# A change to a kernel

A Trainium2 kernel in Tile for eight cores. Each change is traced through the code before it is run; then its result is given, and at the end why.

## The inputs

From the reference program:

~~~python
kernel_name = 'mk_adj_preln_d1_adj_r2_a7cd4d'
_drawn_inputs = setup_float32
def setup_float32(seed: int=0):
    np.random.seed(seed)
    _w = jnp.asarray
    def _rec_inputs():
        import jax
        import jax.numpy as jnp
        _gk = jax.random.key(0)
        x = -9.806e-05 + 1 * jax.random.normal(jax.random.fold_in(_gk, 1), (8192, 128), jnp.float32)
        _a = jax.random.bernoulli(jax.random.fold_in(_gk, 2), 0.000488281, (8192, 8192))
        _a = jnp.logical_or(_a, jnp.eye(8192, dtype=bool))
        _af = _a.astype(jnp.float32)
        adj = _af
        return (x, adj)
    x, adj = _rec_inputs()
    def _L0_gnn_setup():
        import jax, jax.numpy as jnp
        import numpy as np
        N, F_IN, HEADS, F_OUT = (2048, 128, 4, 32)
        DENSITY = 0.05
        key = jax.random.key(0)
        k_x, k_adj, k_w, k_as, k_ad, k_b = jax.random.split(key, 6)
        x = jax.random.normal(k_x, (N, F_IN), dtype=jnp.float32)
        adj = (jax.random.uniform(k_adj, (N, N)) < DENSITY).astype(jnp.float32)
        adj = jnp.maximum(adj, jnp.eye(N, dtype=jnp.float32))
        weight = jax.random.normal(k_w, (HEADS * F_OUT, F_IN), dtype=jnp.float32) * 0.1
        att_src = jax.random.normal(k_as, (1, HEADS, F_OUT), dtype=jnp.float32) * 0.1
        att_dst = jax.random.normal(k_ad, (1, HEADS, F_OUT), dtype=jnp.float32) * 0.1
        bias = jax.random.normal(k_b, (HEADS * F_OUT,), dtype=jnp.float32) * 0.1
        return {'x': x, 'adj_matrix': adj, 'weight': weight, 'att_src': att_src, 'att_dst': att_dst, 'bias': bias}
    _L0_gnn_all = _L0_gnn_setup()
    _L0_gnn_in = {k: v for k, v in _L0_gnn_all.items() if k in ('weight', 'att_src', 'att_dst', 'bias')}
    del _L0_gnn_all
    return {'x': x, 'adj': adj, 'L0_gnn_weight': _L0_gnn_in['weight'], 'L0_gnn_att_src': _L0_gnn_in['att_src'], 'L0_gnn_att_dst': _L0_gnn_in['att_dst'], 'L0_gnn_bias': _L0_gnn_in['bias']}
def setup_float32(seed=0):
    import zlib
    import numpy as np
    out = dict(_drawn_inputs(seed))
    spreads = {}
    factors = {}
    for name, (base, spread) in spreads.items():
        noise = np.random.default_rng([zlib.crc32(name.encode()), seed]).standard_normal(out[name].shape)
        drawn = base * np.exp(spread * noise) if base else spread * noise
        out[name] = jnp.asarray(drawn.astype(out[name].dtype))
    for name, factor in factors.items():
        out[name] = (out[name] * factor).astype(out[name].dtype)
    return out
def setup_inputs():
    return {k: jnp.asarray(v).astype(jnp.bfloat16) for k, v in setup_float32(0).items()}
~~~

## The kernel

This version passes the check below.

~~~python
import numpy as np
from concourse import mybir
import concourse.bass as bass
from concourse.libnrt import PhysicalAddress
from concourse.replica_groups import logical_to_physical_core_id
from concourse.kernels.custom_comms.operand import get_peer_info
AX = ("core_a", "core_b", "hbm")
BF = mybir.dt.bfloat16
F32 = mybir.dt.float32
U32 = mybir.dt.uint32
I32 = mybir.dt.int32
OP = mybir.AluOpType
ACT = mybir.ActivationFunctionType
AXX = mybir.AxisListType.X
GROUPS = [list(range(8))]
NO = 13
BASE = 128
SLOT = 44 * 24
def input_shard_spec():
    return {"x": (AX, None), "adj": (None, AX)}
def _bf16_bits(a):
    u = np.ascontiguousarray(a, np.float32).view(np.uint32)
    return (u >> 16).astype(np.uint16)
def _constants():
    p = np.arange(128)
    B = np.zeros((128, 8, 44), np.float32)
    for t in range(8):
        B[p, t, p // 3] = 2.0 ** (8 * (p % 3) + t + 1)
    B[:, :, 43] = -1.0
    ident = np.eye(128, dtype=np.float32)
    upper = (p[:, None] < p[None, :]).astype(np.float32)
    incl = (p[:, None] <= p[None, :]).astype(np.float32)
    itb = np.broadcast_to(np.arange(256, dtype=np.float32), (128, 256))
    mask4 = (p[:, None] // 32 == np.arange(4)[None, :]).astype(np.float32)
    b16 = np.concatenate([_bf16_bits(a.reshape(128, -1)) for a in (B, ident, upper, incl, itb, mask4)], 1)
    f32 = np.concatenate([
        p[:, None].astype(np.float32) + 0 * np.zeros((128, 2)),
        p[:, None] + 128.0 * np.array([0, 1, 0, 1])[None, :],
        np.broadcast_to(np.repeat(24.0 * 88 * np.arange(4), 8), (128, 32)),
        np.broadcast_to(np.arange(NO, dtype=np.float32), (128, NO)),
        np.broadcast_to(np.array([0.5, NO + 0.5, 256.5, 128.5]), (128, 4)),
        np.zeros((128, 1)),
    ], 1).astype(np.float32)
    return np.concatenate([np.ascontiguousarray(b16).view(np.float32), f32], 1)
def kernel(tc, ins, outs):
    nc = tc.nc
    x, adj, out = ins["x"], ins["adj"], outs[0]
    W = ins["L0_gnn_weight"]
    asrc, adst, bias = ins["L0_gnn_att_src"], ins["L0_gnn_att_dst"], ins["L0_gnn_bias"]
    V, S, G, T = nc.vector, nc.scalar, nc.gpsimd, nc.tensor
    table = nc.dram_tensor("table", [BASE + 8 * SLOT, 68], F32)
    carr = _constants()
    cdram = nc.inline_tensor(carr)
    NC_ = carr.shape[1]
    with tc.manual_schedule(), tc.sbuf_pool(name="k", bufs=1) as kp, tc.sbuf_pool(name="adjp", bufs=5) as ap_, \
            tc.sbuf_pool(name="adj0", bufs=3) as ap0, \
            tc.sbuf_pool(name="wk", bufs=2) as wk, \
            tc.psum_pool(name="pw", bufs=2) as pw, tc.psum_pool(name="pz", bufs=2) as pz, \
            tc.psum_pool(name="pm", bufs=1) as pm:
        xt = kp.tile([128, 4, 2, 128], BF, name="xt")
        nc.sync.dma_start(out=xt[:], in_=x[:, :].rearrange("(c p b) f -> p c b f", p=128, b=2))
        wt = kp.tile([128, 128], BF, name="wt")
        S.dma_start(out=wt[:], in_=W[:, :])
        att = kp.tile([128, 2], BF, name="att")
        with nc.allow_non_contiguous_dma(reason="small"):
            G.dma_start(out=att[:, 0:1], in_=asrc[:, :, :].rearrange("a h f -> (h f) a"))
            G.dma_start(out=att[:, 1:2], in_=adst[:, :, :].rearrange("a h f -> (h f) a"))
        cst = kp.tile([128, NC_], F32, name="cst")
        nc.sync.dma_start(out=cst[:], in_=cdram[:, :])
        bia = kp.tile([128, 128], BF, name="bia")
        S.dma_start(out=bia[:], in_=bias[:].partition_broadcast(128))
        cb = cst[:].bitcast(BF)
        o = 0
        def take(n):
            nonlocal o
            o += n
            return cb[:, o - n:o]
        B = take(352).rearrange("p (t w) -> p t w", t=8)
        ident, upper, incl, itb, mask4 = take(128), take(128), take(128), take(256), take(4)
        o //= 2
        ip = cst[:, o:o + 1]
        ipe = cst[:, o + 2:o + 6]
        qoff = cst[:, o + 6:o + 38]
        itn = cst[:, o + 38:o + 38 + NO]
        lim = cst[:, o + 38 + NO:o + 42 + NO]
        eps = kp.tile([128, 1], F32, name="eps")
        V.memset(eps[:], 1e-5)
        warm = kp.tile([128, 1], F32, name="warm")
        S.activation(out=warm[:], in_=eps[:], func=ACT.Sqrt)
        null = kp.tile([1, 68], F32, name="null")
        G.memset(null[:, 0:64], 0.0)
        G.memset(null[:, 64:68], -1e30)
        nc.sync.dma_start(out=table[0:1, :], in_=null[:])
        f8 = kp.tile([128, 64], F32, name="f8")
        G.memset(f8[:], 0.0)
        G.memset(f8[:, 0:64:9], -1.0)
        flag = kp.tile([128, 8], F32, name="flag")
        gpid = G.partition_id()
        G.tensor_copy(out=flag[:], in_=f8[:, bass.ds(gpid * 8, 8)])
        every = kp.tile([128, 8, 1024], BF, name="every")
        G.memset(every[:].rearrange("p a b -> p (a b)").bitcast(F32), 0.0)
        zf = every[:].rearrange("p a b -> p (a b)").bitcast(F32)
        S.dma_start(out=table[1:BASE, :], in_=zf[0:BASE - 1, 0:68])
        S.dma_start(out=table[BASE:, :].rearrange("(r q) f -> r q f", r=8)[:, 1024:SLOT, :].rearrange(
            "r q f -> r (q f)"), in_=zf[0:8, 0:(SLOT - 1024) * 68])
        st = kp.tile([128, 8, 6], F32, name="st")
        mv = kp.tile([128, 8, 2], F32, name="mv")
        for t in range(8):
            V.bn_stats(out=st[:, t, :], in_=xt[:, t // 2, t % 2, :])
        for t in range(8):
            V.bn_aggr(out=mv[:, t, :], in_=st[:, t, :])
        rstd = kp.tile([128, 8], F32, name="rstd")
        S.activation(out=rstd[:], in_=mv[:, :, 1], func=ACT.Sqrt, bias=eps[:], scale=1.0)
        V.reciprocal(out=rstd[:], in_=rstd[:])
        nm = kp.tile([128, 8], F32, name="nm")
        V.scalar_tensor_tensor(out=nm[:], in0=mv[:, :, 0], scalar=-1.0, in1=rstd[:], op0=OP.mult, op1=OP.mult)
        attf = kp.tile([128, 2], F32, name="attf")
        V.tensor_copy(out=attf[:], in_=att[:])
        A8 = kp.tile([128, 8], BF, name="A8")
        V.tensor_scalar(out=A8[:, 0:4], in0=mask4, scalar1=attf[:, 0:1], scalar2=None, op0=OP.mult)
        V.tensor_scalar(out=A8[:, 4:8], in0=mask4, scalar1=attf[:, 1:2], scalar2=None, op0=OP.mult)
        wx = kp.tile([128, 136], BF, name="wx")
        pt0 = pm.tile([128, 512], BF, name="m0")
        T.transpose(pt0[:, 0:128], wt[:], ident)
        V.tensor_copy(out=wx[:, 0:128], in_=pt0[:, 0:128])
        pv0 = pm.tile([128, 408], F32, name="m1")
        T.matmul(pv0[:, 0:8], wt[:], A8[:], start=True, stop=True)
        V.tensor_copy(out=wx[:, 128:136], in_=pv0[:, 0:8])
        own = kp.tile([128, 8, 68], F32, name="own")
        ownb = own[:].bitcast(BF)
        dloc = kp.tile([128, 8, 4], F32, name="dloc")
        y = kp.tile([128, 8, 128], BF, name="y")
        hT = kp.tile([128, 8, 128], BF, name="hT")
        for t in range(8):
            xs = xt[:, t // 2, t % 2, :]
            if t % 2 == 0:
                V.tensor_scalar(out=y[:, t, :], in0=xs, scalar1=mv[:, t, 0:1], scalar2=rstd[:, t:t + 1],
                                op0=OP.subtract, op1=OP.mult)
            else:
                S.activation(out=y[:, t, :], in_=xs, func=ACT.Identity, bias=nm[:, t:t + 1], scale=rstd[:, t:t + 1])
        for u in range(2):
            pt = pz.tile([128, 512], BF, name="Z")
            for t in range(4):
                T.transpose(pt[:, 128 * t:128 * t + 128], y[:, 4 * u + t, :], ident)
            ho = hT[:, 4 * u:4 * u + 4, :].rearrange("p t m -> p (t m)")
            if u == 0:
                S.activation(out=ho, in_=pt[:], func=ACT.Relu)
            else:
                V.tensor_scalar(out=ho, in0=pt[:], scalar1=0.0, scalar2=None, op0=OP.max)
        for u in range(3):
            ts = range(3 * u, min(8, 3 * u + 3))
            pv = (pm.tile([128, 408], F32, name="m1") if u == 2 else pw.tile([128, 408], F32, name=f"Wp{u}"))
            for j, t in enumerate(ts):
                T.matmul(pv[:, 136 * j:136 * j + 136], hT[:, t, :], wx[:], start=True, stop=True)
            n = len(ts)
            pvv = pv[:, 0:136 * n].rearrange("p (t f) -> p t f", t=n)
            S.copy(ownb[:, 3 * u:3 * u + n, 0:128], pvv[:, :, 0:128])
            V.tensor_copy(out=own[:, 3 * u:3 * u + n, 64:68], in_=pvv[:, :, 128:132])
            V.tensor_copy(out=dloc[:, 3 * u:3 * u + n, :], in_=pvv[:, :, 132:136])
        negI = kp.tile([128, 8, 128], BF, name="negI")
        for r in range(8):
            V.tensor_scalar(out=negI[:, r, :], in0=ident, scalar1=flag[:, r:r + 1], scalar2=None, op0=OP.mult)
        res = kp.tile([128, 8, 128], BF, name="res")
        cnt = kp.tile([128, 5, 2], F32, name="cnt")
        nvs = kp.tile([128, 5, 2], F32, name="nvs")
        fall = kp.tile([16, 8, 4], F32, name="fall")
        full = kp.tile([128, 8, 1024], BF, name="full")
        ones = kp.tile([128, 128], BF, name="ones")
        G.memset(ones[:], 1.0)
        oes = kp.tile([128, 5, 4], F32, name="oes")
        tv = table[BASE:, :].rearrange("(r q) f -> r (q f)", r=8)[:, 0:1024 * 68].rearrange(
            "r (p f) -> p r f", p=128)
        with tc.collective(replica_groups=GROUPS, shared_outs=[tv, every[:], fall[:], full[:]], sems=7) as cc:
            inc = cc.remote_dma_broadcast_einops(tv, own[:].rearrange("p t f -> p (t f)"), remote_sem=cc.sems[4],
                                                 repeat="R p f -> S p R f")
            cc.wait_inc(cc.sems[4], inc, acquire=[tv])
            sself = kp.tile([128, 32], F32, name="sself")
            V.tensor_tensor(out=sself[:].rearrange("p (t h) -> p t h", h=4), in0=dloc[:], in1=own[:, :, 64:68],
                            op=OP.add)
            V.scalar_tensor_tensor(out=sself[:], in0=sself[:], scalar=0.2, in1=sself[:], op0=OP.mult, op1=OP.max)
            mself = kp.tile([128, 8, 4, 34], BF, name="mself")
            S.activation(out=mself[:].rearrange("p t h f -> p (t h) f"),
                         in_=sself[:].unsqueeze(2).to_broadcast([128, 32, 34]), func=ACT.Exp)
            V.tensor_tensor(out=mself[:, :, :, 0:32], in0=mself[:, :, :, 0:32],
                            in1=ownb[:, :, 0:128].rearrange("p t (h f) -> p t h f", h=4), op=OP.mult)
            YW = NO + 6
            Y = kp.tile([128, 8, 2, YW], BF, name="Y")
            V.memset(Y[:, :, 1, :], 0.0)
            V.tensor_copy(out=Y[:, :, 0, NO + 1], in_=ip.to_broadcast([128, 8]))
            V.tensor_copy(out=Y[:, :, 0, NO + 2:], in_=dloc[:])
            V.tensor_tensor(out=Y[:, :, 1, NO + 2:], in0=dloc[:], in1=Y[:, :, 0, NO + 2:], op=OP.subtract)
            xb = kp.tile([128, 8, 128], BF, name="xb")
            V.tensor_tensor(out=xb[:], in0=xt[:].rearrange("p c b f -> p (c b) f"),
                            in1=bia[:].unsqueeze(1).to_broadcast([128, 8, 128]), op=OP.add)
            Wps, Zs, held = {}, {}, {}
            def load(c, j):
                rp, rb = divmod(j, 2)
                if c not in Wps:
                    Wps[c] = [pw.tile([128, 8, 44], F32, name=f"Wp{b}") for b in range(2)]
                Wp = Wps[c]
                if c == 3 and j in held:
                    pc = held[j]
                else:
                    pc = (ap0 if c == 0 and j < 3 else ap_).tile([128, 8, 256], BF, name="pc")
                nc.sync.dma_start(
                    out=pc[:],
                    in_=adj[2048 * rp:2048 * (rp + 1), 256 * c:256 * (c + 1)].rearrange(
                        "(q p b) m -> p q b m", p=128, b=2)[:, :, rb, :])
                for b in range(2):
                    for q in range(8):
                        r, a = 2 * rp + q // 4, q % 4
                        T.matmul(Wp[b][:, r, :], pc[:, q, b::2], B[:, 2 * a + rb, :],
                                 start=(rb == 0 and q == 0), stop=False)
                        if rb == 1 and a == 3:
                            T.matmul(Wp[b][:, r, :], negI[:, r, :], B[:, 2 * c + b, :], start=False, stop=(q == 7))
            class Seg:
                def __init__(s, sg, c, quarters, ke, ne):
                    s.sg, s.c, s.qs, s.ke, s.ne = sg, c, quarters, ke, ne
                    s.nq, s.q0 = len(quarters), quarters[0]
                    s.L, s.E = 8 * s.nq, 128 * ne
                    s.id = f"_{s.nq}"
                def t(s, shape, dt, name):
                    return wk.tile(shape, dt, name=name + s.id)
                def top(s, rp):
                    j = rp - s.q0
                    if j == 0:
                        s.V8 = s.t([128, 2, s.L], F32, "V8")
                        s.I8 = s.t([128, 2, s.L], U32, "I8")
                    w = [Wps[s.c][b][:, 2 * rp:2 * rp + 2, :].rearrange("p r w -> p (r w)") for b in range(2)]
                    for b in range(2):
                        V.max(s.V8[:, b, 8 * j:8 * j + 8], w[b])
                    for b in range(2):
                        V.max_index(s.I8[:, b, 8 * j:8 * j + 8], s.V8[:, b, 8 * j:8 * j + 8], w[b])
                def lists(s, fill=()):
                    fill = iter(fill)
                    bubble = lambda: next(fill, lambda: None)()
                    L, q0, ke, ne = s.L, s.q0, s.ke, s.ne
                    V8, I8 = s.V8, s.I8
                    Tk = s.t([128, 3, 2, L], F32, "Tk")
                    If = s.t([128, 2, L], F32, "If")
                    R = s.t([128, 3, 2, L], F32, "R")
                    mask = lambda k: V.tensor_scalar(out=Tk[:, k].bitcast(I32), in0=V8[:].bitcast(I32),
                                                     scalar1=0x7F800000, scalar2=None, op0=OP.bitwise_and)
                    mask(0)
                    V.scalar_tensor_tensor(out=If[:], in0=I8[:], scalar=24.0,
                                           in1=qoff[:, 8 * q0:8 * q0 + L].unsqueeze(1).to_broadcast([128, 2, L]),
                                           op0=OP.mult, op1=OP.add)
                    V.tensor_tensor(out=V8[:], in0=V8[:], in1=Tk[:, 0], op=OP.subtract)
                    mask(1)
                    V.tensor_tensor(out=V8[:], in0=V8[:], in1=Tk[:, 1], op=OP.subtract)
                    bubble()
                    mask(2)
                    bubble()
                    V.scalar_tensor_tensor(out=R[:], in0=Tk[:].bitcast(I32), scalar=2.0 ** -23,
                                           in1=If[:].unsqueeze(1).to_broadcast([128, 3, 2, L]),
                                           op0=OP.mult, op1=OP.add)
                    K16 = s.K16 = s.t([128, 2, 16], F32, "K16")
                    R2 = s.t([128, 2, 3, L], F32, "R2")
                    rb_ = [R[:, :, b, :] for b in range(2)]
                    bubble()
                    Rf = R[:].rearrange("p j b l -> p (j b l)")
                    V.scalar_tensor_tensor(out=Rf, in0=Tk[:].rearrange("p j b l -> p (j b l)"), scalar=0.0,
                                           in1=Rf, op0=OP.is_gt, op1=OP.mult)
                    for b in range(2):
                        V.max(K16[:, b, 0:8], rb_[b])
                    ix = s.ix = s.t([128, 2, ke + ne], U32, "ix")
                    V.tensor_copy(out=ix[:, :, 0:ke], in_=K16[:, :, 0:ke])
                    g = s.g = [s.t([128, 2, n, 68], F32, f"g{i}") for i, n in enumerate((ke, ne))]
                    for b in range(2):
                        for k in range(ke):
                            G.indirect_dma_start(g[0][:, b, k, :], None, table[:, :],
                                                 bass.IndirectOffsetOnAxis(ap=ix[:, b, k:k + 1], axis=0))
                            if s.c == 2 and b * ke + k == 5:
                                held[7] = ap0.tile([128, 8, 256], BF, name="pc")
                                G.memset(held[7][:, 0, 0:1], 0.0)
                    for b in range(2):
                        V.match_replace(R2[:, b], K16[:, b, 0:8], rb_[b], 0.0)
                    for b in range(2):
                        V.max(K16[:, b, 8:16], R2[:, b].rearrange("p j l -> p (j l)"))
                def counts(s):
                    ke, K16 = s.ke, s.K16
                    s.ovb = s.t([128, 2], BF, "ovb")
                    sj = s.t([128, 2, 16], BF, "sj")
                    with nc.allow_low_precision("counts up to 16"):
                        for b in range(2):
                            S.activation(out=sj[:, b, ke:], in_=K16[:, b, ke:], func=ACT.Sign,
                                         accum_out=s.ovb[:, b:b + 1])
                def pack0(s):
                    ke, c = s.ke, s.c
                    po = pm.tile([128, 4], F32, name="m0")
                    T.matmul(po[:, 0:2], upper, s.ovb[:], start=True, stop=True)
                    T.matmul(po[:, 2:4], incl, s.ovb[:], start=True, stop=True)
                    Yc = s.Yc = Y[:, 2 * c:2 * c + 2, :, :]
                    V.tensor_copy(out=Yc[:, :, 0, 0:NO], in_=s.K16[:, :, ke:ke + NO])
                    V.tensor_tensor(out=Yc[:, :, 1, 0:NO], in0=s.K16[:, :, ke:ke + NO], in1=Yc[:, :, 0, 0:NO],
                                    op=OP.subtract)
                    s.po = po
                def pack1(s):
                    E, Yc, po = s.E, s.Yc, s.po
                    Ao = s.Ao = s.t([128, 4, E], BF, "Ao")
                    V.tensor_copy(out=Yc[:, :, 0, NO], in_=po[:, 0:2])
                    V.tensor_copy(out=oes[:, s.sg, :], in_=po[:])
                    obs = s.t([128, 4], F32, "obs")
                    S.activation(out=obs[:, 0:2], in_=po[:, 0:2], func=ACT.Copy, bias=0.5, scale=-1.0)
                    S.activation(out=obs[:, 2:4], in_=po[:, 2:4], func=ACT.Copy, bias=-0.5, scale=1.0)
                    for j in range(4):
                        if j % 2 == 0:
                            V.tensor_scalar(out=Ao[:, j, :], in0=itb[:, 0:E], scalar1=oes[:, s.sg, j:j + 1],
                                            scalar2=(-2.0 if j < 2 else 2.0), op0=OP.is_lt, op1=OP.mult)
                        else:
                            S.activation(out=Ao[:, j, :], in_=itb[:, 0:E], func=ACT.Sign, bias=obs[:, j:j + 1],
                                         scale=(1.0 if j < 2 else -1.0))
                def pack2(s):
                    ke, ne, Ao, Yc = s.ke, s.ne, s.Ao, s.Yc
                    n = 2 * ne
                    py = pm.tile([128, n, YW], F32, name="m1")
                    for b in range(2):
                        for e in range(ne):
                            for k in range(4):
                                T.matmul(py[:, b * ne + e, :], Ao[:, 2 * (k // 2) + b, 128 * e:128 * e + 128],
                                         Yc[:, b, k % 2, :], start=(k == 0), stop=(k == 3))
                    rk = s.t([128, n], F32, "rk")
                    V.scalar_tensor_tensor(out=rk[:].rearrange("p (b e) -> p b e", b=2),
                                           in0=py[:, :, NO].rearrange("p (b e) -> p b e", b=2), scalar=-0.5,
                                           in1=ipe.rearrange("p (b e) -> p b e", b=2)[:, :, 0:ne],
                                           op0=OP.mult, op1=OP.add)
                    kc = s.t([128, n], F32, "kc")
                    for j in range(n):
                        jk = s.t([128, NO], F32, "jk")
                        V.scalar_tensor_tensor(out=jk[:], in0=itn, scalar=rk[:, j:j + 1], in1=py[:, j, 0:NO],
                                               op0=OP.is_equal, op1=OP.mult, accum_out=kc[:, j:j + 1])
                    V.tensor_scalar(out=s.ix[:, :, ke:ke + ne], in0=kc[:].rearrange("p (b e) -> p b e", b=2),
                                    scalar1=0.5, scalar2=None, op0=OP.mult)
                    yv = s.yv = s.t([128, n, 5], F32, "yv")
                    S.activation(out=yv[:], in_=py[:, :, NO + 1:], func=ACT.Copy, scale=0.5)
                    for b in range(2):
                        for e in range(ne):
                            G.indirect_dma_start(s.g[1][:, b, e, :], None, table[:, :],
                                                 bass.IndirectOffsetOnAxis(ap=s.ix[:, b, ke + e:ke + e + 1], axis=0))
                def onehot(s):
                    n, yv = 2 * s.ne, s.yv
                    s.Sm = s.t([128, n, 128], BF, "Sm")
                    Sa = s.t([128, n, 128], BF, "Sa")
                    for j in range(n):
                        S.activation(out=Sa[:, j, :], in_=itb[:, 0:128], func=ACT.Abs, bias=yv[:, j, 0:1], scale=-1.0)
                    S.activation(out=s.Sm[:], in_=Sa[:], func=ACT.Relu, bias=1.0, scale=-1.0)
                def checks(s):
                    q0, nq, sg = s.q0, s.nq, s.sg
                    sk = s.t([128, 16], BF, "sk")
                    for b in range(2):
                        S.activation(out=sk[:], in_=s.K16[:, b, :], func=ACT.Sign, accum_out=nvs[:, sg, b:b + 1])
                        ng = s.t([128, 2 * nq, 44], BF, "ng")
                        S.activation(out=ng[:], in_=Wps[s.c][b][:, 2 * q0:2 * (q0 + nq), :], func=ACT.Relu,
                                     scale=-1.0, accum_out=cnt[:, sg, b:b + 1])
                def scores(s, parts=(0, 1)):
                    for f in s.score_steps(parts):
                        f()
                def score_steps(s, parts=(0, 1)):
                    c, ke, ne, g = s.c, s.ke, s.ne, s.g
                    if 0 in parts:
                        s.C = s.t([128, 2 * (ke + ne), 4], F32, "C")
                    C = s.C
                    Cf = s.span(C, parts).rearrange("p k h -> p (k h)")
                    steps = [
                        lambda: V.tensor_tensor(
                            out=C[:, 0:2 * ke, :].rearrange("p (b k) h -> p b k h", b=2), in0=g[0][:, :, :, 64:68],
                            in1=dloc[:, 2 * c:2 * c + 2, :].unsqueeze(2).to_broadcast([128, 2, ke, 4]), op=OP.add),
                        lambda: V.tensor_tensor(
                            out=C[:, 2 * ke:, :], in0=g[1][:, :, :, 64:68].rearrange("p b k h -> p (b k) h"),
                            in1=s.yv[:, :, 1:5], op=OP.add)]
                    return [steps[i] for i in parts] + [
                        lambda: V.scalar_tensor_tensor(out=Cf, in0=Cf, scalar=0.2, in1=Cf, op0=OP.mult, op1=OP.max)]
                def span(s, t, parts):
                    return t[:, (0 if 0 in parts else 2 * s.ke):(2 * (s.ke + s.ne) if 1 in parts else 2 * s.ke)]
                def weights(s, parts=(0, 1)):
                    if 0 in parts:
                        s.M = s.t([128, 2 * (s.ke + s.ne), 4, 34], BF, "M")
                    C, M = s.span(s.C, parts), s.span(s.M, parts)
                    n = C.shape[1]
                    S.activation(out=M.rearrange("p k h f -> p (k h) f"),
                                 in_=C.rearrange("p k h -> p (k h)").unsqueeze(2).to_broadcast([128, 4 * n, 34]),
                                 func=ACT.Exp)
                def messages(s, parts=(0, 1)):
                    for i in parts:
                        M = s.span(s.M, (i,))
                        gb = s.g[i][:].rearrange("p b k f -> p (b k) f").bitcast(BF)
                        V.tensor_tensor(out=M[:, :, :, 0:32], in0=M[:, :, :, 0:32],
                                        in1=gb[:, :, 0:128].rearrange("p k (h f) -> p k h f", h=4), op=OP.mult)
                def collect(s, first, last, parts=(0, 1)):
                    c, ke, ne, M = s.c, s.ke, s.ne, s.M
                    if first:
                        Zs[c] = pz.tile([128, 2, 136], F32, name="Z")
                    Z = Zs[c]
                    for b in range(2):
                        if first:
                            T.matmul(Z[:, b, :], ident, mself[:, 2 * c + b].rearrange("p h f -> p (h f)"),
                                     start=(b == 0), stop=False)
                    for i in parts:
                        for b in range(2):
                            for k in range((ke, ne)[i]):
                                T.matmul(Z[:, b, :], s.Sm[:, b * ne + k, :] if i else ident,
                                         M[:, (2 * ke + b * ne if i else b * ke) + k].rearrange("p h f -> p (h f)"),
                                         start=False, stop=(last and i == 1 and b == 1 and k == ne - 1))
            def final(c):
                normalize(c, Zs[c][:])
            def normalize(c, Z):
                Zv = Z.rearrange("p b (h f) -> p (b h) f", h=4)
                rd = wk.tile([128, 8], F32, name="rd")
                V.reciprocal(out=rd[:], in_=Zv[:, :, 32])
                zt = wk.tile([128, 8, 32], BF, name="zt")
                V.tensor_tensor(out=zt[:], in0=Zv[:, :, 0:32], in1=rd[:].unsqueeze(2).to_broadcast([128, 8, 32]),
                                op=OP.mult)
                V.tensor_tensor(out=res[:, 2 * c:2 * c + 2, :].rearrange("p b f -> p (b f)"),
                                in0=zt[:].rearrange("p k f -> p (k f)"),
                                in1=xb[:, 2 * c:2 * c + 2, :].rearrange("p b f -> p (b f)"), op=OP.add)
            def send(c):
                src = res[:, 2 * c:2 * c + 2, :].rearrange("p b f -> p (b f)")
                for arm in tc.SwitchCoreId([mybir.EngineType.Pool], n=128):
                    base, rank = arm.logical - arm.logical % 8, arm.logical % 8
                    pa = lambda r: PhysicalAddress.from_phys(logical_to_physical_core_id(base + r, 0), node_id=0)
                    to = get_peer_info(arm.pa, pa(0))
                    cc.remote_dma(every[:, rank, 256 * c:256 * (c + 1)], src, remote_sem=cc.sems[c],
                                  pid=to.peer_pid, routing_id=to.peer_routing_id, dma_engine_mask=to.peer_dma_mask)
                    if rank == 0:
                        total = sum(bin(get_peer_info(pa(r), pa(0)).peer_dma_mask).count("1") for r in range(8))
                        cc.wait_inc(cc.sems[c], total, acquire=[every[:, :, 256 * c:256 * (c + 1)]])
            def store(c, every=every):
                ov_ = out[:, :].rearrange("(r k p b) f -> p r k (b f)", p=128, k=4, b=2)[:, :, c, :]
                nc.sync.dma_start(out=ov_, in_=every[:, :, 256 * c:256 * (c + 1)])
            def verdict():
                fl = kp.tile([128, 4], BF, name="fl")
                ft = kp.tile([128, 10], F32, name="ft")
                fu = kp.tile([128, 10], F32, name="fu")
                jk = kp.tile([128, 10], F32, name="jk")
                V.tensor_tensor(out=ft[:], in0=cnt[:].rearrange("p s b -> p (s b)"),
                                in1=nvs[:].rearrange("p s b -> p (s b)"), op=OP.not_equal)
                V.tensor_tensor(out=fu[:].rearrange("p (s b) -> p s b", b=2), in0=oes[:, :, 2:4], in1=oes[:, :, 0:2],
                                op=OP.subtract)
                f4 = kp.tile([128, 4], F32, name="f4")
                V.tensor_reduce(out=f4[:, 0:1], in_=ft[:], axis=AXX, op=OP.max)
                V.tensor_reduce(out=f4[:, 1:2], in_=fu[:], axis=AXX, op=OP.max)
                V.tensor_reduce(out=f4[:, 2:3], in_=oes[:, 0:3, 2:4], axis=mybir.AxisListType.XY, op=OP.max)
                V.tensor_reduce(out=f4[:, 3:4], in_=oes[:, 3:5, 2:4], axis=mybir.AxisListType.XY, op=OP.max)
                V.tensor_tensor(out=fl[:], in0=f4[:], in1=lim, op=OP.is_gt)
                pf = pm.tile([16, 4], F32, name="m0")
                T.matmul(pf[:], ones[:, 0:16], fl[:], start=True, stop=True)
                fs = kp.tile([16, 4], F32, name="fs")
                V.tensor_copy(out=fs[:], in_=pf[:])
                inc = cc.remote_dma_broadcast_einops(fall[:], fs[:], remote_sem=cc.sems[5],
                                                     repeat="R p f -> S p R f")
                cc.wait_inc(cc.sems[5], inc, acquire=[fall[:]])
            def verdict2():
                ff = kp.tile([16, 1], F32, name="ff")
                V.tensor_reduce(out=ff[:], in_=fall[:], axis=mybir.AxisListType.XY, op=OP.add)
                fi = kp.tile([16, 1], I32, name="fi")
                V.tensor_copy(out=fi[:], in_=ff[:])
                return fi
            def dense():
                dB = kp.tile([128, 4, 1024], F32, name="dB")
                acc = kp.tile([128, 8, 136], F32, name="acc")
                V.memset(acc[:], 0.0)
                onesf = kp.tile([128, 128], F32, name="onesf")
                V.memset(onesf[:], 1.0)
                for t in range(8):
                    dg = wk.tile([128, 4, 128], F32, name="dg")
                    V.tensor_tensor(out=dg[:], in0=ident.unsqueeze(1).to_broadcast([128, 4, 128]),
                                    in1=dloc[:, t, :].unsqueeze(2).to_broadcast([128, 4, 128]), op=OP.mult)
                    pd = pm.tile([128, 4, 128], F32, name="m0")
                    T.matmul(pd[:].rearrange("p h m -> p (h m)"), onesf[:], dg[:].rearrange("p h m -> p (h m)"),
                             start=True, stop=True)
                    c0 = 256 * (t // 2) + t % 2
                    V.tensor_copy(out=dB[:, :, c0:c0 + 255:2], in_=pd[:])
                at = kp.tile([128, 1024], BF, name="at")
                hr = kp.tile([128, 68], F32, name="hr")
                Cd = kp.tile([128, 1024], F32, name="Cd")
                td = kp.tile([128, 4, 1024], BF, name="td")
                tn = kp.tile([128, 4, 1024], BF, name="tn")
                arows = adj[:, :].rearrange("(r a p b) m -> r a b p m", r=8, a=4, b=2)
                trows = table[BASE:, :].rearrange("(r q) f -> r q f", r=8)[:, 0:1024, :].rearrange(
                    "r (p k) f -> r k p f", k=8)
                with tc.For_i(0, 8) as r:
                    with tc.For_i(0, 4) as a, tc.For_i(0, 2) as b:
                        nc.sync.dma_start(out=at[:], in_=arows[bass.ds(r, 1), bass.ds(a, 1), bass.ds(b, 1), :, :].rearrange(
                            "o q k p m -> (o q k p) m"))
                        nc.sync.dma_start(out=hr[:], in_=trows[bass.ds(r, 1), bass.ds(a * 2 + b, 1), :, :].rearrange(
                            "o q p f -> (o q p) f"))
                        for h in range(4):
                            V.tensor_scalar(out=Cd[:], in0=dB[:, h, :], scalar1=hr[:, 64 + h:65 + h],
                                            scalar2=None, op0=OP.add)
                            V.scalar_tensor_tensor(out=Cd[:], in0=Cd[:], scalar=0.2, in1=Cd[:], op0=OP.mult,
                                                   op1=OP.max)
                            S.activation(out=Cd[:], in_=Cd[:], func=ACT.Exp)
                            V.tensor_tensor(out=td[:, h, :], in0=Cd[:], in1=at[:], op=OP.mult)
                            V.tensor_tensor(out=tn[:, h, :], in0=td[:, h, :], in1=at[:], op=OP.mult)
                        hb = hr[:].bitcast(BF)
                        for t in range(8):
                            c0 = 256 * (t // 2) + t % 2
                            pq = pm.tile([128, 4, 34], F32, name="m1")
                            for h in range(4):
                                T.matmul(pq[:, h, 0:32], tn[:, h, c0:c0 + 255:2], hb[:, 32 * h:32 * h + 32],
                                         start=True, stop=True)
                                T.matmul(pq[:, h, 32:33], td[:, h, c0:c0 + 255:2], ones[:, 0:1], start=True,
                                         stop=True)
                            av = acc[:, t, :].rearrange("p (h f) -> p h f", h=4)[:, :, 0:33]
                            V.tensor_tensor(out=av, in0=av, in1=pq[:, :, 0:33], op=OP.add)
                for c in range(4):
                    normalize(c, acc[:, 2 * c:2 * c + 2, :])
                inc = cc.remote_dma_broadcast_einops(full[:], res[:].rearrange("p t f -> p (t f)"),
                                                     remote_sem=cc.sems[6], repeat="R p f -> S p R f")
                cc.wait_inc(cc.sems[6], inc, acquire=[full[:]])
                for c in range(4):
                    store(c, full)
            s0, s1, s2 = (Seg(c, c, [0, 1, 2, 3], 3, 2) for c in range(3))
            s3, s4 = Seg(3, 3, [0, 1], 2, 1), Seg(4, 3, [2, 3], 2, 1)
            p1 = p2 = None
            for s in (s0, s1, s2, s3):
                c = s.c
                if p1:
                    p1.lists()
                    p1.counts()
                load(c, 0)
                load(c, 1)
                if p1:
                    p1.pack0()
                s.top(0)
                if p1:
                    p1.pack1()
                load(c, 2)
                if p2:
                    p2.scores()
                    p2.weights()
                if p1:
                    p1.pack2()
                    p1.onehot()
                if p2:
                    p2.messages()
                load(c, 3)
                if p2:
                    p2.collect(True, True)
                s.top(1)
                if c == 3:
                    s3.lists()
                    s3.counts()
                load(c, 4)
                load(c, 5)
                if p2:
                    final(p2.c)
                if c == 3:
                    s3.pack0()
                if p1:
                    p1.checks()
                if c < 3:
                    s.top(2)
                    if p2:
                        send(p2.c)
                    load(c, 6)
                    load(c, 7)
                    s.top(3)
                p2, p1 = p1, s
            s3.pack1()
            s4.top(2)
            load(3, 6)
            s3.pack2()
            s3.onehot()
            send(1)
            load(3, 7)
            store(0)
            store(1)
            s4.top(3)
            s4.lists(s2.score_steps())
            s2.weights()
            s4.counts()
            s4.pack0()
            s4.pack1()
            s2.messages()
            s4.pack2()
            s2.collect(True, True)
            s3.scores()
            s3.weights()
            s4.onehot()
            s3.messages()
            s3.collect(True, False)
            final(2)
            send(2)
            store(2)
            for part in ((0,), (1,)):
                s4.scores(part)
                s4.weights(part)
                s4.messages(part)
                s4.collect(False, 1 in part, part)
            s3.checks()
            s4.checks()
            final(3)
            send(3)
            store(3)
            verdict()
            fi = verdict2()
            again = nc.values_load(fi[0:1, 0:1], min_val=0, max_val=1 << 20)
            with tc.If(again != 0, preferred_fallthrough_block=False):
                dense()
~~~

## The check

Each version is built for the chip and then run in the instruction-level simulator with its race detector on. The run must end, and the outputs must be finite and agree with the reference within bounds. A version can fail by a data race, a semaphore race, a deadlock, NaN or inf, wrong values, a read of memory that it has not written, or a refusal by the build. The simulator fills memory that was never written with NaN and refuses most reads of bytes that still belong to an earlier tile. Tile gives a tile its slot at its first write; tiles of one tag take their slots in the order in which the code first writes them, while other ready work may be reordered; a deadlock over slots is found when the kernel is built.

## Change 1, to the kernel above

~~~diff
--- before.py
+++ after.py
@@ -38,7 +38,6 @@
         p[:, None] + 128.0 * np.array([0, 1, 0, 1])[None, :],
         np.broadcast_to(np.repeat(24.0 * 88 * np.arange(4), 8), (128, 32)),
         np.broadcast_to(np.arange(NO, dtype=np.float32), (128, NO)),
-        np.broadcast_to(np.array([0.5, NO + 0.5, 256.5, 128.5]), (128, 4)),
         np.zeros((128, 1)),
     ], 1).astype(np.float32)
     return np.concatenate([np.ascontiguousarray(b16).view(np.float32), f32], 1)
@@ -82,7 +81,6 @@
         ipe = cst[:, o + 2:o + 6]
         qoff = cst[:, o + 6:o + 38]
         itn = cst[:, o + 38:o + 38 + NO]
-        lim = cst[:, o + 38 + NO:o + 42 + NO]
         eps = kp.tile([128, 1], F32, name="eps")
         V.memset(eps[:], 1e-5)
         warm = kp.tile([128, 1], F32, name="warm")
@@ -163,7 +161,7 @@
         res = kp.tile([128, 8, 128], BF, name="res")
         cnt = kp.tile([128, 5, 2], F32, name="cnt")
         nvs = kp.tile([128, 5, 2], F32, name="nvs")
-        fall = kp.tile([16, 8, 4], F32, name="fall")
+        fall = kp.tile([16, 8, 30], F32, name="fall")
         full = kp.tile([128, 8, 1024], BF, name="full")
         ones = kp.tile([128, 128], BF, name="ones")
         G.memset(ones[:], 1.0)
@@ -427,29 +425,27 @@
             def store(c, every=every):
                 ov_ = out[:, :].rearrange("(r k p b) f -> p r k (b f)", p=128, k=4, b=2)[:, :, c, :]
                 nc.sync.dma_start(out=ov_, in_=every[:, :, 256 * c:256 * (c + 1)])
-            def verdict():
-                fl = kp.tile([128, 4], BF, name="fl")
-                ft = kp.tile([128, 10], F32, name="ft")
-                fu = kp.tile([128, 10], F32, name="fu")
-                jk = kp.tile([128, 10], F32, name="jk")
-                V.tensor_tensor(out=ft[:], in0=cnt[:].rearrange("p s b -> p (s b)"),
-                                in1=nvs[:].rearrange("p s b -> p (s b)"), op=OP.not_equal)
-                V.tensor_tensor(out=fu[:].rearrange("p (s b) -> p s b", b=2), in0=oes[:, :, 2:4], in1=oes[:, :, 0:2],
-                                op=OP.subtract)
-                f4 = kp.tile([128, 4], F32, name="f4")
-                V.tensor_reduce(out=f4[:, 0:1], in_=ft[:], axis=AXX, op=OP.max)
-                V.tensor_reduce(out=f4[:, 1:2], in_=fu[:], axis=AXX, op=OP.max)
-                V.tensor_reduce(out=f4[:, 2:3], in_=oes[:, 0:3, 2:4], axis=mybir.AxisListType.XY, op=OP.max)
-                V.tensor_reduce(out=f4[:, 3:4], in_=oes[:, 3:5, 2:4], axis=mybir.AxisListType.XY, op=OP.max)
-                V.tensor_tensor(out=fl[:], in0=f4[:], in1=lim, op=OP.is_gt)
-                pf = pm.tile([16, 4], F32, name="m0")
-                T.matmul(pf[:], ones[:, 0:16], fl[:], start=True, stop=True)
-                fs = kp.tile([16, 4], F32, name="fs")
-                V.tensor_copy(out=fs[:], in_=pf[:])
-                inc = cc.remote_dma_broadcast_einops(fall[:], fs[:], remote_sem=cc.sems[5],
-                                                     repeat="R p f -> S p R f")
+            def flags():
+                fl = kp.tile([128, 3, 5, 2], BF, name="fl")
+                fu = kp.tile([128, 5, 2], F32, name="fu")
+                ft = kp.tile([128, 5, 2], F32, name="ft")
+                G.tensor_tensor(out=ft[:], in0=cnt[:], in1=nvs[:], op=OP.subtract)
+                G.tensor_scalar(out=fl[:, 0], in0=ft[:], scalar1=0.0, scalar2=None, op0=OP.not_equal)
+                G.tensor_tensor(out=fu[:], in0=oes[:, :, 2:4], in1=oes[:, :, 0:2], op=OP.subtract)
+                G.tensor_scalar(out=fl[:, 1], in0=fu[:], scalar1=NO + 0.5, scalar2=None, op0=OP.is_gt)
+                for lo, hi, n in ((0, 3, 256.5), (3, 5, 128.5)):
+                    G.tensor_scalar(out=fl[:, 2, lo:hi, :], in0=oes[:, lo:hi, 2:4], scalar1=n, scalar2=None,
+                                    op0=OP.is_gt)
+                pf = pm.tile([16, 30], F32, name="m0")
+                T.matmul(pf[:], ones[:, 0:16], fl[:].rearrange("p a s b -> p (a s b)"), start=True, stop=True)
+                fs = kp.tile([16, 30], F32, name="fs")
+                S.copy(fs[:], pf[:])
+                return fs
+            def verdict(fs):
+                return cc.remote_dma_broadcast_einops(fall[:], fs[:], remote_sem=cc.sems[5],
+                                                      repeat="R p f -> S p R f")
+            def verdict2(inc):
                 cc.wait_inc(cc.sems[5], inc, acquire=[fall[:]])
-            def verdict2():
                 ff = kp.tile([16, 1], F32, name="ff")
                 V.tensor_reduce(out=ff[:], in_=fall[:], axis=mybir.AxisListType.XY, op=OP.add)
                 fi = kp.tile([16, 1], I32, name="fi")
@@ -542,12 +538,12 @@
                     s3.lists()
                     s3.counts()
                 load(c, 4)
-                load(c, 5)
-                if p2:
-                    final(p2.c)
                 if c == 3:
                     s3.pack0()
-                if p1:
+                load(c, 5)
+                if p2 and c < 3:
+                    final(p2.c)
+                if p1 and c < 3:
                     p1.checks()
                 if c < 3:
                     s.top(2)
@@ -559,42 +555,45 @@
                 p2, p1 = p1, s
             s3.pack1()
             s4.top(2)
+            s3.pack2()
             load(3, 6)
-            s3.pack2()
             s3.onehot()
-            send(1)
+            s2.checks()
             load(3, 7)
             store(0)
-            store(1)
             s4.top(3)
             s4.lists(s2.score_steps())
             s2.weights()
             s4.counts()
             s4.pack0()
             s4.pack1()
+            s3.checks()
             s2.messages()
             s4.pack2()
             s2.collect(True, True)
             s3.scores()
             s3.weights()
+            final(1)
+            send(1)
+            store(1)
             s4.onehot()
+            s4.checks()
             s3.messages()
             s3.collect(True, False)
             final(2)
+            fs = flags()
             send(2)
-            store(2)
+            inc = verdict(fs)
             for part in ((0,), (1,)):
                 s4.scores(part)
                 s4.weights(part)
                 s4.messages(part)
                 s4.collect(False, 1 in part, part)
-            s3.checks()
-            s4.checks()
             final(3)
             send(3)
+            fi = verdict2(inc)
+            again = nc.values_load(fi[0:1, 0:1], min_val=0, max_val=1 << 20)
+            store(2)
             store(3)
-            verdict()
-            fi = verdict2()
-            again = nc.values_load(fi[0:1, 0:1], min_val=0, max_val=1 << 20)
             with tc.If(again != 0, preferred_fallthrough_block=False):
                 dense()
~~~

### Trace

1. The hunks, in order.
 - `_constants` drops four f32 columns and `lim` goes.
 - `fall` grows from `[16, 8, 4]` to `[16, 8, 30]`.
 - `verdict` splits into `flags` (GpSimd arithmetic, a matmul into tag `m0`, a ScalarE copy), `verdict` (broadcast on `sems[5]`) and `verdict2(inc)` (wait and reduce).
 - At c=3, `s3.pack0()` precedes `load(3,5)`; `final(1)` and `s2.checks()` leave the loop.
 - In the tail, `s3.pack2` precedes `load(3,6)`. `s2.checks`, `s3.checks`, `s4.checks`, `final(1)`, `send(1)` and `store(1)` get new places.
 - `flags` goes before `send(2)` and the broadcast after it. `verdict2` and `values_load` come before `store(2)` and `store(3)`.

2. Do the constant offsets still fit? The bf16 part has 352+128·3+256+4 = 996 columns, so `o` becomes 498. The f32 part is now 2+4+32+13+1 = 52 columns, so `NC_` is 550. `ip` is at 498, `ipe` at 500..503, `qoff` at 504..535 and `itn` at 536..548. The removed columns came after all of these. The limits 0.5, 13.5, 256.5 and 128.5 reappear as immediates, apart from the first, which becomes an exact `not_equal` with 0. No use of `lim` remains.

3. Shapes in `flags`: `cnt` and `nvs` are `[128,5,2]`, as are `ft`, `fu` and `fl[:, 0]`. `oes[:, :, 2:4]` is `[128,5,2]`. The pairs (0,3) and (3,5) write `fl[:, 2]` as `[128,3,2]` and `[128,2,2]`, so all 30 elements of `fl` are written. The matmul takes bf16 `ones[:, 0:16]` and 30 bf16 columns into `pf[16,30]`, 120 bytes of one bank. Sums reach at most 128, exact in fp32. `fs` and `fall[16,8,30]` agree under `"R p f -> S p R f"`.

4. Are the engine operands legal? The GpSimd operations touch `cnt`, `nvs`, `oes`, `ft`, `fu` and `fl`, all from `kp` in SBUF. The Trainium skill bars GpSimd from PSUM only, and PSUM is read here by `S.copy(fs[:], pf[:])` on ScalarE. The successive Pool instructions read the same partitions they wrote, so the warning about different Q7 cores does not bite, and Tile tracks these tiles anyway. The skill does not list which comparison operations Pool takes; that remains a residual doubt.

5. Is every value read by `flags` written first? `cnt` and `nvs` columns 0 and 1 come from `p1.checks()` at c=1 and c=2. Column 2 comes from the new `s2.checks()`, column 3 from `s3.checks()` before `s2.messages`, and column 4 from `s4.checks()` after `s4.onehot`. `oes` columns 0 to 4 come from the five `pack1` calls, the last being `s4.pack1()`. All precede `fs = flags()`.

6. Do late checks read live PSUM? `pw` has two slots per tag. Tag `Wp0` is written in the order start tile, `Wps[0]`, `Wps[1]`, `Wps[2]`, `Wps[3]`, on slots 0, 1, 0, 1, 0. `Wps[3]` needs `Wps[1]` released, which `s1.checks()` at c=2 still does. Nothing follows `Wps[2]` in slot 1, so `s2.checks()` may be late. `s3.checks()` reads rows 0..3 and `s4.checks()` rows 4..7 of `Wps[3]`, after `load(3,7)` in the code. V's `s4.top(3)` shares that bank, and the bank-level dependency orders the pair. `K16_4` has two slots and only s0, s1, s2 use it; `K16_2` serves s3 and s4 only. Neither is overwritten before its check.

7. Can postponing `final(1)` deadlock tag `Z`? With two slots, first writes run pt, pt, Zs[0], Zs[1], Zs[2], Zs[3]. Zs[2] takes slot 0, freed by `final(0)` at c=2, where `p2 and c < 3` holds. Zs[3] takes slot 1, read by `final(1)`. The new tail has `s2.collect`, `s3.scores`, `s3.weights`, `final(1)`, then `s3.collect(True, False)`. The release precedes the claim, and `final(1)` needs only the collect at c=3. The cycle does not form.

8. Tags `m0` and `m1`: s2's `po` is read by `s2.pack1` before `s3.pack0` writes the next. s3's `po` is read by `s3.pack1` before `s4.pack0`, and s4's by `s4.pack1` before `pf`. `m1` gets s2's, s3's and s4's `py` in turn, each read within its `pack2`. With one slot each, the order is consistent.

9. PE order: `s3.pack0` now stands between loads 4 and 5, and needs `s3.counts`, hence `top(0)` and `top(1)`, hence loads 0 to 3. `s3.pack2` stands before load 6 and needs `s3.pack1`. V's `s4.top(2)` reads rows 4 and 5, supplied by loads 4 and 5. None needs a load queued behind it. The `pc` tiles free as earlier load matmuls finish, and `held[7]` is untouched.

10. Do the cross-core waits close a loop? Rank 0 waits on `sems[1]` in `send(1)`, after its own s4 gathers. Its `flags` arithmetic, and so the PE matmul and later collects, may be held until all cores have sent chunk 1. Other ranks have no wait in `send`, so they run through send(1), send(2), their broadcast and send(3) without rank 0. They stop only in `verdict2(inc)` on `sems[5]`. Rank 0 broadcasts after its `sems[2]` wait, which those sends satisfy; its `sems[3]` wait is met by sends preceding `verdict2` everywhere. Every wait is supplied.

11. Semaphores: indices 0..3 serve chunks, 4 the table, 5 `fall`, 6 `full`; none gains a second use. The gap between broadcast and wait holds only `sems[3]` traffic. `fall` has no earlier local access that a peer's early write could meet, and its reduce follows `acquire=[fall[:]]`.

12. Stores: `store(1)` follows `send(1)`, and `store(2)`, `store(3)` follow sends 2 and 3 with `acquire` on their columns. `res` columns are written by `final(c)` before each send. Holding two stores behind `values_load` only delays the sync queue, as all adjacency loads stand ahead. The dense branch's stores come later in the code.

13. Space: `fall` adds 896 bytes and the new small tiles roughly 200. A rough sum (kp near 98 KB, adjacency tiles 33 KB, `wk` near 47 KB) leaves tens of KB under 208 KiB. PSUM still uses 4+2+2 banks.

14. Weighing: no fault was found. The riskiest new ordering is the delayed release of Zs[1], closed by `final(1)` standing before `s3.collect(True, False)`. Next is the early broadcast, closed by `cc.wait_inc(cc.sems[5], inc, acquire=[fall[:]])`. What is left is Pool comparison legality, on which nothing printed decides against. The version is expected to pass.

Verdict before the run: it passes the check (chance of passing: 80 in 100).

### Result

The version was refused by the build.

~~~text
AssertionError: tensor_scalar on nc.gpsimd: op0=not_equal and op1=bypass must each be one of bypass, add, subtract, mult, max, min, is_equal, is_gt, is_ge, is_le, is_lt, the Pool engine's TENSOR_SCALAR op set (neuron-cc: NCC_IXCG966 "Instruction engine check failed (Pool)"; a bit-vector op pair is a Vector-engine-only form there, NCC_IBIR766). not_equal and the bit-vector ops run on nc.vector.tensor_scalar; divide, pow, mod and abs_max on neither engine's tensor_scalar
~~~

## Trying a fix

The message refuses a `tensor_scalar` on `nc.gpsimd` with `op0=not_equal` and `op1=bypass`: each must come from a list that holds `is_equal`, `is_gt` and `is_lt`, but not `not_equal`. One printed line matches, `G.tensor_scalar(out=fl[:, 0], in0=ft[:], scalar1=0.0, scalar2=None, op0=OP.not_equal)` in `flags`. The old `verdict` ran `not_equal` through `V.tensor_tensor`; the change moved the comparison to GpSimd. Step 4 left Pool's comparison operations as a doubt only. The other `G.tensor_scalar` lines use `is_gt`, which is listed. A repair that stays on GpSimd can supply 1 for a nonzero difference and 0 otherwise with listed operations. `is_equal` against 0.0 followed by `is_lt` against 0.5 does so in one instruction. VectorE would also take `not_equal`, but this keeps the arithmetic on GpSimd, where the change put it.

~~~diff
--- before.py
+++ after.py
@@ -431,5 +431,5 @@
                 ft = kp.tile([128, 5, 2], F32, name="ft")
                 G.tensor_tensor(out=ft[:], in0=cnt[:], in1=nvs[:], op=OP.subtract)
-                G.tensor_scalar(out=fl[:, 0], in0=ft[:], scalar1=0.0, scalar2=None, op0=OP.not_equal)
+                G.tensor_scalar(out=fl[:, 0], in0=ft[:], scalar1=0.0, scalar2=0.5, op0=OP.is_equal, op1=OP.is_lt)
                 G.tensor_tensor(out=fu[:], in0=oes[:, :, 2:4], in1=oes[:, :, 0:2], op=OP.subtract)
                 G.tensor_scalar(out=fl[:, 1], in0=fu[:], scalar1=NO + 0.5, scalar2=None, op0=OP.is_gt)
~~~

Both operations of the patched line stand in the list of the message. A zero difference gives 1, then 0; a nonzero one gives 0, then 1, so `fl[:, 0]` holds what the change intended. No tile, shape, semaphore or order moves. The build stopped before the later parts were tried, so the postponed `final(1)`, the late checks and the early broadcast could still hide a second fault, though the waits and slots traced for them close. Chance of passing: 82 in 100.

The patched version passed the check.

The run confirms the message's refusal was the fault and that one edited line removes it; the patched version was not run on a chip. The patch cures the fault and gives up nothing of the change: the comparison stays on GpSimd and no order is added. The code shows no other place to mend. The passing inputs do not prove every nonzero difference raises its flag; that rests on the arithmetic.

## Why change 1 failed

The deciding rule comes from the message of the build: an operation is legal for one instruction on one engine, and Pool's `tensor_scalar` set has the ordered comparisons and `is_equal` but not the inequality. The operand's memory and dtype play no part in that rule.

Before the change the comparison was `V.tensor_tensor(out=ft[:], ...)`, so both its engine and its instruction form kept it clear of this set.

On a chip. The build refuses this version, so no program exists and nothing reaches a chip.

The trace in hindsight. Step 4 stopped short. It asked whether the operands are legal, settled the memory side (SBUF only, PSUM read by ScalarE), then left the comparison operations that Pool takes as "a residual doubt". Step 14 again named "Pool comparison legality" and still forecast a pass. The place was reached but the fault was not established.

What the printed code showed: the one `OP.not_equal` of the passing kernel ran on `V`, none of its `G` instructions was a `tensor_scalar`, and the diff put the operation on a Pool instruction form with no precedent there. The operation list itself came with the message, so before the run a reader needed to know the Pool set. Step 2 passed the change to "an exact `not_equal` with 0" on arithmetic alone.

Apart from the fault, step 10 reads `cc.wait_inc` as a stop: it has rank 0 wait inside `send(1)`, perhaps hold its `flags` arithmetic there, and broadcast only after a `sems[2]` wait. By default the call executes nothing and holds no engine; this core's later accesses to the `acquire=` buffers wait, here the stores from `every` and the reduce of `fall`. Step 13 also miscounts: by its shape `fall` grows from 128 to 960 bytes per partition, which is 832 and not 896. The patched version passed with that size.

To carry over. When a change moves arithmetic from VectorE to GpSimd, check each `op0` and `op1` against the Pool operation set for that instruction: `not_equal` is outside it for `tensor_scalar`, while `is_equal` with 0.0 followed by `is_lt` against 0.5 expresses the same test against zero.
